# A change to a kernel

A Trainium2 kernel in raw Bass. Each change is traced through the code before it is run; then its result is given, and at the end why.

## The inputs

From the reference program:

~~~python
kernel_name = 'mk_audio_tower_d2_tok_audfeat512_r4_de65a2'
~~~

The reference program's inputs, by name, type and shape:

~~~text
x: float32 [32, 256, 7]
L0_tok_W: float32 [128, 4680]
L0_tok_b: float32 [128]
L0_attn_Wq: float32 [128, 128]
L0_attn_bq: float32 [128]
L0_attn_Wk: float32 [128, 128]
L0_attn_bk: float32 [128]
L0_ffn_Wr: float32 [128, 8]
L0_ffn_br: float32 [8]
L0_ffn_W1: float32 [8, 128, 512]
L0_ffn_b1: float32 [8, 512]
L0_ffn_W2: float32 [8, 512, 128]
L0_ffn_b2: float32 [8, 128]
L1_attn_Wq: float32 [128, 128]
L1_attn_bq: float32 [128]
L1_attn_Wk: float32 [128, 128]
L1_attn_bk: float32 [128]
L1_attn_Wv: float32 [128, 128]
L1_attn_bv: float32 [128]
L1_attn_Wo: float32 [128, 128]
L1_attn_bo: float32 [128]
L1_attn_rel_k: float32 [137, 16]
L1_attn_rel_v: float32 [137, 16]
L1_ffn_gate_w: float32 [64, 128]
L1_ffn_w1: float32 [64, 128, 64]
L1_ffn_w3: float32 [64, 128, 64]
L1_ffn_w2: float32 [64, 64, 128]
L1_ffn_sw1: float32 [128, 128]
L1_ffn_sw3: float32 [128, 128]
L1_ffn_sw2: float32 [128, 128]
~~~

## The kernel

This version passes the check below. Parts that the changes do not touch are left out, as marked.

~~~python
import concourse.bass as bass
from concourse import mybir
from contextlib import ExitStack
import numpy as np
FP32 = mybir.dt.float32
FP32R = mybir.dt.float32r
BF16 = mybir.dt.bfloat16
U32 = mybir.dt.uint32
I32 = mybir.dt.int32
ALU = mybir.AluOpType
ACT = mybir.ActivationFunctionType
AX = mybir.AxisListType
P = 128
B, T, CIN, D = 32, 256, 7, 128
# ... lines 15 to 17 left out
NT = 2 * B
# ... lines 19 to 31 left out
    def sb(self, name, shape, dt=FP32):
        return self.stack.enter_context(self.nc.sbuf_tensor(f"{self.stage}_{name}", shape, dt))
# ... lines 34 to 41 left out
        self.sb = {name: bench.sb(name, shape) for name, (shape, _) in tensors.items()}
# ... lines 43 to 79 left out
def signature_tokens(nc, K, h, stats, x_t, step_time, w_main, w_low, tok_b, consts, fuzzy, behind):
# ... lines 81 to 86 left out
    after, upto, ident = K["after"], K["upto"], K["ident"]
    early, late, narrow, c_in = consts
    with Bench(nc, "tok") as m:
# ... lines 90 to 130 left out
        acc_ready, sum_ready = m.sem("acc_ready"), m.sem("sum_ready")
# ... lines 132 to 134 left out
        h_ready, h_done = m.sem("h_ready"), m.sem("h_done")
        inc_round, inc_rest = m.sem("inc_round"), m.sem("inc_rest")
        with nc.Block() as block:
# ... lines 138 to 155 left out
            def _(dve):
# ... lines 157 to 211 left out
                def total(b, s):
                    dve.wait_ge(acc_ready, 2 * b + s + 1)
                    dve.wait_ge(q2v_ready, b + 1)
                    nc.vector.tensor_tensor(a3[:, s, :], a3_ps[:, s].rearrange("p j c -> p (j c)"), q2v[:, s, :],
                                            ALU.add).then_inc(sum_ready, 1)
                def combine(b, s, first=False):
                    dve.wait_ge(main_ready, 2 * b + s + 1)
                    if not first:
                        dve.wait_ge(inc_ready, 2 * b + s - 1)
                    nc.vector.tensor_tensor(
                        prod[:, s], main_ps[s][:].rearrange("p (c o) -> p c o", c=C),
                        vt[:, bass.ds(2 * b + s, 1), :].rearrange("p n c -> p (n c)").unsqueeze(2)
                        .to_broadcast([P, C, D]), ALU.mult).then_inc(prod_ready, 1)
                    dve.wait_ge(prod_ready, 2 * b + s + 1)
                    if s == 0 and not first:
                        dve.wait_ge(inc_round, b)
                    nc.vector.tensor_reduce(inc[:, s, :], prod[:, s].rearrange("p c o -> p o c"),
                                            AX.X, ALU.add).then_inc(inc_ready, 1)
                def finish(b):
                    dve.wait_ge(h_ready, b + 1)
# ... lines 232 to 317 left out
            def _(pool):
                vt = tile_view(v)
                def outer_q2(b, first=False):
                    pool.wait_ge(q2_ready, b + 1)
                    if not first:
                        pool.wait_ge(sum_ready, 2 * b)
# ... lines 324 to 344 left out
            def _(act):
                def rounded(b):
                    act.wait_ge(r2v_ready, b + 1)
                    nc.scalar.activation(r2v_p[0][:], r2v[:], ACT.Copy).then_inc(r2v_round, 1)
                def evacuate(b, s, first=False):
# ... lines 350 to 354 left out
                    nc.scalar.activation(feat_low[:, s], low_ps[:, s], ACT.Copy).then_inc(feat_round, 1)
                def increments(b):
                    act.wait_ge(inc_ready, 2 * b + 2)
                    if not isinstance(b, int) or b >= 1:
                        act.wait_ge(h_ready, b)
                    nc.scalar.activation(inc_p[0][:], inc[:], ACT.Copy).then_inc(inc_round, 1)
                for j in range(NA):
                    act.wait_ge(w_in[j], 16)
                    nc.scalar.activation(w_p[0][:, j, :], w[:, j, :], ACT.Copy).then_inc(w_round, 1)
                rounded(0)
                act.wait_ge(low_in, 16)
                nc.scalar.activation(w_low_h[:], w[:, NA:NA + 2, :], ACT.Copy).then_inc(w_round, 1)
# ... lines 367 to 389 left out
            def _(pe):
# ... lines 391 to 410 left out
                def turn(b, s, first=False):
# ... lines 412 to 418 left out
                    pe.wait_ge(sum_ready, 2 * b + s + 1)
# ... lines 420 to 441 left out
                def running_sum(b, first=False, ahead=3):
# ... lines 443 to 453 left out
                    last.then_inc(h_ready, 1)
# ... lines 455 to 539 left out
def one_tile(t, n):
    return t[:, bass.ds(n, 1), :].rearrange("p n k -> p (n k)")
# ... lines 542 to 547 left out
    return nc.scalar.activation(out, one_tile(h, n), ACT.Identity, bias=one_column(shift, n), scale=one_column(rstd, n))
# ... lines 549 to 564 left out
def fuzzy_attention(nc, K, h, mean, rstd, stats, weights, x_slots, no_token, tables, cleared, behind, sent, padded):
    ident = K["ident"]
# ... lines 567 to 573 left out
    with Bench(nc, "fuz") as m:
# ... lines 575 to 582 left out
        score_ps, out_ps = ([m.ps(f"{n}{j}", [P, 2, T]) for j in range(2)] for n in ("score_ps", "out_ps"))
# ... lines 584 to 593 left out
        both = [m.sb(f"both{j}", wide, BF16) for j in range(2)]
        before, chunk_sum = m.sb("before", [P, E0]), m.sb("chunk_sum", [P, E0])
# ... lines 596 to 603 left out
        (x_ready, turned, xT_ready, qk_done, qk_ready, score_done, max_ready, e_ready, inv_ready, by_ready,
         fall_ready, f_ready, fT_done, fT_ready, out_done, h_ready) = (m.sem(n) for n in (
# ... lines 606 to 620 left out
        with nc.Block(no_gpsimd_drain=True) as block:
# ... lines 622 to 630 left out
            def _(dve):
                def rows(b):
                    if b >= U:
                        dve.wait_ge(out_done, b - U + 1)
# ... lines 635 to 643 left out
                def factors(b):
# ... lines 645 to 649 left out
                    nc.vector.reciprocal(inv[r][:], total[r][:]).then_inc(inv_ready, 1)
# ... lines 651 to 661 left out
                def add(b):
                    r = b % 2
                    dve.wait_ge(out_done, b + 1)
                    dve.wait_ge(x_ready, b + 1)
                    hb = h[:, bass.ds(2 * b, 2), :]
                    nc.vector.tensor_tensor(hb, hb, out_ps[r][:, :, 0:D], ALU.add).then_inc(h_ready, 1)
                    dve.wait_ge(h_ready, b + 1)
                    for s in range(2):
                        last = nc.vector.bn_stats(one_tile(stats, 2 * b + s), one_tile(h, 2 * b + s))
                    last.then_inc(stats_ready, 1)
# ... lines 672 to 681 left out
                def choose(c):
# ... lines 683 to 697 left out
                    nc.vector.tensor_tensor(both[j][:], onehot[j][:], K["real"][:, c * CT:(c + 1) * CT].unsqueeze(2)
                                            .to_broadcast(wide), ALU.mult).then_inc(both_ready, 1)
# ... lines 700 to 749 left out
                def last_factors():
                    c = N - 1
                    mean_e, m2_e, mean_o, m2_o = (stats[:, c * CT:NT, k] for k in (1, 2, 4, 5))
                    dve.wait_ge(stats_ready, B)
# ... lines 754 to 788 left out
            def _(act):
# ... lines 790 to 800 left out
                def read_turned(b):
# ... lines 802 to 804 left out
                    nc.scalar.activation(xT[b % 2][:], turn_ps[:, 0, :], ACT.Copy).then_inc(xT_ready, 1)
# ... lines 806 to 821 left out
                def read_fT(b):
                    r = b % 2
                    act.wait_ge(fT_done, b + 1)
                    if b >= 2:
                        act.wait_ge(out_done, b - 1)
                    nc.scalar.activation(fT[r][:], fT_ps[:], ACT.Copy, scale=INV).then_inc(fT_ready, 1)
                def read_rows(c, k):
# ... lines 829 to 831 left out
                    nc.scalar.activation(yT[k][:], route_ps[:], ACT.Copy).then_inc(yT_ready, 1)
# ... lines 833 to 847 left out
            def _(pool):
                link = Chain(pool, gp)
                def factors0(c):
                    j = c % 2
                    tiles = slice(c * CT, (c + 1) * CT)
                    mean_e, m2_e, mean_o, m2_o = (stats[:, tiles, k] for k in (1, 2, 4, 5))
                    pool.wait_ge(stats_ready, (c + 1) * G)
# ... lines 855 to 872 left out
                def send(c):
# ... lines 874 to 877 left out
                    for t in range(CT):
                        if t in (3, 6):
                            pool.wait_ge(out_done, min(G * (c + 2) + 5 + t // 3, B))
# ... lines 881 to 890 left out
            def _(pe):
                def turn(b):
# ... lines 893 to 895 left out
                    for s in range(2):
                        last = nc.tensor.transpose(turn_ps[:, 0, s * P:(s + 1) * P], x[b % U][:, s, :], ident[:])
# ... lines 898 to 914 left out
                def turn_f(b):
# ... lines 916 to 919 left out
                    for s in range(2):
                        for t in range(2):
                            last = nc.tensor.transpose(fT_ps[:, t, s * P:(s + 1) * P],
                                                       f[r][:, s, t * P:(t + 1) * P], ident[:])
                    last.then_inc(fT_done, 1)
                def result(b):
# ... lines 926 to 929 left out
                    if b >= 2:
                        pe.wait_ge(h_ready, b - 1)
                    for s in range(2):
                        for t in range(2):
                            last = nc.tensor.matmul(out_ps[r][:, s, 0:D], fT[r][:, t, s * P:(s + 1) * P],
                                                    x[b % U][:, t, :], start=(t == 0), stop=(t == 1))
                    last.then_inc(out_done, 1)
                def turn_rows(c, k):
# ... lines 938 to 940 left out
                    for t in range(G):
                        last = nc.tensor.transpose(route_ps[:, t, :], y[c % NB][:, k * G + t, 0:D], ident[:])
                    last.then_inc(y_turned, 1)
                def route(c):
                    pe.wait_ge(yT_ready, 2 * c + 2)
                    pe.wait_ge(h_ready, min(G * c + 9, B))
# ... lines 947 to 952 left out
                def count(c):
                    j = c % 2
                    pe.wait_ge(both_ready, c + 1)
                    pe.wait_ge(h_ready, min(G * c + 10, B))
# ... lines 957 to 960 left out
                    for t in range(CT - 1):
                        n = CT - 1 - t
                        nc.tensor.matmul(count_ps[:, t + 1:CT, :], K["ones_b"][:],
                                         both[j][:, t:t + 1, :].to_broadcast([P, n, E0]),
                                         start=False, stop=False, skip_group_check=True)
                    nc.tensor.matmul(count_ps, K["ones_b"][:], before_b[j][:].unsqueeze(1).to_broadcast(wide),
# ... lines 967 to 988 left out
def clear_slots(x_slots, y0_rows, x1_slots, y1_rows, no_token, no_pair, zeros, cleared, cleared1, placed, eng):
    n = PER * AGAIN
    def clear(rows, count, done):
        width = PER * rows.shape[1]
        for r in range(0, count, P * n):
            eng.dma_start(rows[r:r + P * n, :].rearrange("(p k n) d -> p k (n d)", p=P, k=AGAIN),
                          zeros[:, 0:width].unsqueeze(1).to_broadcast([P, AGAIN, width])).then_inc(done, 16)
# ... lines 996 to 1001 left out
def experts_top1(nc, K, x_slots, y0_rows, tile_expert, tile_at, loaded, attention, slots_sent, padded, y_out):
    ident = K["ident"]
# ... lines 1004 to 1006 left out
    with Bench(nc, "exp0") as m:
# ... lines 1008 to 1027 left out
        with nc.Block(no_gpsimd_drain=True) as block:
# ... lines 1029 to 1068 left out
            def _(dve):
# ... lines 1070 to 1100 left out
                def attention_tables(n):
# ... lines 1102 to 1105 left out
                    if 0 <= n < 2 * (P // PIECE):
                        t, lo = ((1, 0), (0, 2 * P))[n // (P // PIECE)]
                        rows = slice(lo + n % (P // PIECE) * PIECE, lo + (n % (P // PIECE) + 1) * PIECE)
                        nc.vector.tensor_tensor(vtab[:, rows, :], vtab[:, rows, :],
                                                vends[:, t:t + 1, 0:HD].to_broadcast([P, PIECE, HD]), ALU.subtract)\
                            .then_inc(table_ready, 1)
                    if n == 2 * (P // PIECE):
                        dve.wait_ge(table_ready, n)
                        nc.vector.tensor_tensor(vends[:], vends[:], bv[:].unsqueeze(1).to_broadcast([P, 2, D]), ALU.add)
# ... lines 1115 to 1120 left out
            def _(act):
                def read_turned(i, j):
# ... lines 1123 to 1126 left out
                    nc.scalar.activation(xT[j % 2][:], turn_ps[j % 2][:, 0:P], ACT.Copy).then_inc(xT_ready, 1)
                def weights(i, j):
# ... lines 1129 to 1132 left out
                    nc.scalar.activation(w2n[j % 2][:], w2_sb[:, bass.ds(ex, 1), :].rearrange("p a n -> p (a n)"),
                                         ACT.Copy).then_inc(w2_ready, 1)
# ... lines 1135 to 1145 left out
            def _(pe):
                def turn(i, j):
# ... lines 1148 to 1151 left out
                    nc.tensor.transpose(turn_ps[j % 2][:, 0:P], x[j][:, 0:D], ident[:]).then_inc(turned, 1)
# ... lines 1153 to 1191 left out
H, HD, MAX_REL = 8, 16, 68
# ... lines 1193 to 1201 left out
VC = 2 * HD
ROW = 2048 + QUAD * HD
# ... lines 1204 to 1210 left out
def attention_weights(bench, w):
    def rows(name):
        return w[name].partition_broadcast(P)
    return Ahead(bench, {
# ... lines 1215 to 1221 left out
        "key_table": ([P, KWIN], w["rel_ktab"]), "value_table": ([P, VWIN, HD], w["rel_vtab"])})
def relative_attention(nc, K, h, mean, rstd, stats, y0_rows, o_rows, q_rows, weights, x1_slots, xT_rows, placed, y0_out, sent):
    SCALE = 1.0 / float(D) ** 0.5
    ident = K["ident"]
    with Bench(nc, "rel") as m:
        wq_sb, bq_sb, wk_sb, bk_sb, wv_sb, bv_sb, wo_sb, bo_sb, vends_sb, ktab, vtab = (
            weights.sb[n] for n in "wq bq wk bk wv bv wo bo value_ends key_table value_table".split())
        x, xT, qT = m.sb("x", [P, 2, D]), m.sb("xT", [P, T]), m.sb("qT", [P, T])
        v = [m.sb(f"v{r}", [P, 2, 2, H, VC]) for r in range(2)]
        q_head = [[m.sb(f"q_head{r}_{k}", [P, T // QUAD, H, QUAD], FP32R) for k in "hl"] for r in range(2)]
# ... lines 1232 to 1234 left out
        q_rep = m.sb("q_rep", [P, H, T // 2])
        q_pos = [m.sb(f"q_pos{r}", [P, T // (2 * QUAD), H, QUAD]) for r in range(2)]
        e = [m.sb(f"e{j}", [P, UB, T]) for j in range(2)]
# ... lines 1238 to 1246 stand in the diff
        rv_ps, o_t = t_flat[:, 0, 0:UB * QUAD * HD].rearrange("p (n c) -> p n c", n=UB), t_flat[:, 1, 0:T]
# ... lines 1248 to 1253 stand in the diff
         rv_done, rv_read, rv_out, rv_in, o_read, ot_done, ot_read, rden_ready, sum_ready, o_ready, oT_done, oT_ready,
         out_done, h_ready) = (
             m.sem(n) for n in (
                 "zeroed x_ready xT_done xT_ready q_done k_done q_ready kh_ready kl_ready qh_ready ql_ready "
                 "q_out q_in qp_ready v_done v_ready s_done max_ready e_ready t_done eT_a eT_v pv_done "
                 "rv_done rv_read rv_out rv_in o_read ot_done ot_read rden_ready sum_ready o_ready oT_done oT_ready "
                 "out_done h_ready").split())
# ... lines 1261 to 1272 left out
        both = [m.sb(f"both{j}", wide, BF16) for j in range(2)]
        before, before_b, chunk_sum = m.sb("before", [P, E1N]), m.sb("before_b", [P, E1N], BF16), m.sb("chunk_sum", [P, E1N])
# ... lines 1275 to 1283 left out
        (stats_ready, gp, rstd_ready, rows_ready, rows_turned, route_read, logit_done, top_ready, odds_ready, vec, both_ready, count_done,
         work_ready, place_ready, before_ready, share_ready, over_ready) = (m.sem(n) for n in (
             "stats_ready gp rstd_ready rows_ready rows_turned route_read logit_done top_ready odds_ready vec both_ready count_done "
# ... lines 1287 to 1298 left out
        MID = 4 * CH
        spread_n, var_n, root_n, newton_n = (m.sb(n, [P, REST]) for n in "spread_n var_n root_n newton_n".split())
# ... lines 1301 to 1306 stand in the diff
        def chunk_at(bb, lag):
            return (bb - lag) // RB if bb >= lag and (bb - lag) % RB == 0 and (bb - lag) // RB < NC1 else None
# ... lines 1309 to 1312 left out
        def have(b):
            return not isinstance(b, int) or 0 <= b < B
        def after(b, n):
            return not isinstance(b, int) or b >= n
# ... lines 1317 to 1330 left out
        def locate(engine, eng, link, q):
# ... lines 1332 to 1339 left out
            link(engine.tensor_tensor(valid[:], valid[:], K["real"][:, tiles].unsqueeze(1).to_broadcast(small), ALU.mult))
# ... lines 1341 to 1350 left out
            link(engine.tensor_tensor(share_of[:], (odds[q % 2] if late(q) else sig)[:],
                                      over[:].unsqueeze(1).to_broadcast(small), ALU.mult))
            engine.tensor_scalar(x1[n][:, :, :, SHARE_AT].rearrange("p t k -> p k t"), share_of[:],
                                 ROUTE_SCALE, None, ALU.mult).then_inc(share_ready, 1)
        with nc.Block(no_gpsimd_drain=True) as block:
            @block.sync
            def _(sp):
                def repeat_queries(b, r):
# ... lines 1359 to 1363 left out
                    if after(b, 1):
                        sp.wait_ge(qp_ready, b)
                    for f in range(2):
                        for i in range(QUAD):
                            at = 64 * f + HD * i
                            sp.dma_start(q_rep[at:at + HD],
                                         q_rows[r][:, f].rearrange("(h d) u t -> d h (u t)", d=HD)).then_inc(q_in, 16)
                def turn_rows(b, s):
# ... lines 1372 to 1378 stand in the diff
                    sp.wait_ge(rv_out, 128 * b + 64 * s + 64)
                    diagonal = bass.AP(o_rows[s].tensor, 0, [[ROW + HD, P], [QUAD * ROW, H], [1, HD]])
                    sp.dma_start(rv_tok[:, s, :].rearrange("q (h d) -> q h d", h=H), diagonal).then_inc(rv_in, 16)
# ... lines 1382 to 1384 left out
                def step(b, r):
                    if after(b, 1):
                        turn_rows(b - 1, 1)
                    turn_rows(b, 0)
                    if have(b + 2):
# ... lines 1390 to 1404 left out
                sp.wait_ge(rv_in, 16 * 2 * B)
# ... lines 1406 to 1408 left out
            def _(pe):
                def turn_x(b):
                    pe.wait_ge(x_ready, b + 1)
                    if after(b, 1):
                        pe.wait_ge(v_ready, b)
                    for s in range(2):
                        last = nc.tensor.transpose(pa[:, s * P:(s + 1) * P], x[:, s, :], ident[:])
# ... lines 1416 to 1458 left out
                def turn_e(b, u):
                    pe.wait_ge(e_ready, NU * b + u + 1)
                    if after(b, 1) or u > 0:
                        pe.wait_ge(rv_read, NU * b + u)
                    if u % 2 == 1 and (u > 1 or after(b, 1)):
                        pe.wait_ge(ot_read, 2 * b + u // 2)
# ... lines 1465 to 1470 left out
                    for t in range(2):
                        for n in range(UB):
                            last = nc.tensor.transpose(t_ps[:, t, n, :], e[u % 2][:, n, t * P:(t + 1) * P], ident[:])
                    last.then_inc(t_done, 1)
                def positions(b, u):
# ... lines 1476 to 1487 left out
                                    vtab[:, w:w + QUAD, :].rearrange("p u d -> p (u d)"),
                                    start=(t == near[0]), stop=(t == near[-1]), skip_group_check=True)
                    last.then_inc(rv_done, 1)
# ... lines 1491 to 1498 stand in the diff
                            for j in range(4):
                                hd = 4 * g + j
                                queries = eT[s][:, t].rearrange("p n (c h i) -> p h (n c) i", h=H, i=QUAD)
# ... lines 1502 to 1505 left out
                def turn_o(b, s, last=False):
                    pe.wait_ge(o_read, 2 * b + s + 1)
                    if not last:
                        pe.wait_ge(eT_v, NU * b + 2 * s + 3)
# ... lines 1510 to 1522 stand in the diff
                        pe.wait_ge(top_ready, b)
                    if b + LAG_X >= LAG_COUNT:
                        pe.wait_ge(work_ready, (b + LAG_X - LAG_COUNT) // RB + 1)
                    for t in range(2):
                        last = nc.tensor.transpose(to_turn[:, t * P:(t + 1) * P],
                                                   x1[b // RB % NX1][:, 2 * (b % RB) + t, 0, 0:D], ident[:])
# ... lines 1529 to 1535 left out
                def count(q):
# ... lines 1537 to 1539 left out
                    for t in range(CT1 - 1):
                        n = CT1 - 1 - t
                        nc.tensor.matmul(count_ps[:, t + 1:CT1, :], K["ones_b"][:],
                                         both[j][:, t:t + 1, :].to_broadcast([P, n, E1N]),
                                         start=False, stop=False, skip_group_check=True)
                    nc.tensor.matmul(count_ps, K["ones_b"][:], before_b[:].unsqueeze(1).to_broadcast(wide),
                                     start=False, stop=True, skip_group_check=True).then_inc(count_done, 1)
                def route(bb, u):
# ... lines 1548 to 1551 left out
                        if LAG_TOP <= bb < B + LAG_TOP:
                            logits(bb - LAG_TOP)
                    if u == 3 and LAG_X <= bb < B + LAG_X:
# ... lines 1555 to 1566 stand in the diff
                        content(b2, u2, r2)
# ... lines 1568 to 1574 stand in the diff
                        pe.wait_ge(eT_v, NU * b + u + 1)
                        route(b, u)
# ... lines 1577 to 1583 stand in the diff
                        project_v(b + 2)
                    if u == 3:
                        pe.wait_ge(eT_v, NU * b + u + 1)
# ... lines 1587 to 1590 left out
                    if have(b2):
# ... lines 1592 to 1603 left out
                    position_scores(0, 0, 0)
                    content(0, 1, 0)
                    position_scores(0, 1, 0)
# ... lines 1607 to 1623 stand in the diff
                    count(NC1 - 1)
                run(slot, head, tail)
            @block.scalar
            def _(act):
                def read_x(b):
                    act.wait_ge(xT_done, b + 1)
                    nc.scalar.activation(xT[:], pa, ACT.Copy).then_inc(xT_ready, 1)
                def read_k(b, r):
                    act.wait_ge(k_done, b + 1)
                    if after(b, 2):
# ... lines 1634 to 1639 left out
                def read_q(b):
                    act.wait_ge(q_done, b + 1)
                    if after(b, 1):
# ... lines 1643 to 1651 left out
                def round_queries(b, r, pairs):
                    act.wait_ge(q_ready, b + 1)
                    if after(b, 2):
                        act.wait_ge(s_done, NU * (b - 1))
                    act.wait_ge(set_up, 2)
                    for k in pairs:
                        nc.scalar.activation(of_heads(q_head[r][0], k), of_pair(0, k).bitcast(FP32), ACT.Copy)\
                            .then_inc(qh_ready, 1)
                def exps(b, u):
                    act.wait_ge(max_ready, NU * b + u + 1)
                    if after(b, 1) or u >= 2:
# ... lines 1663 to 1667 left out
                def read_eT(b, u):
                    s, n = u // 2, UB * (u % 2)
                    act.wait_ge(t_done, NU * b + u + 1)
                    if after(b, 1):
                        act.wait_ge(pv_done, 2 * b + s - 1)
                    nc.scalar.activation(eT[s][:, 0, n:n + UB], t_ps[:, 0], ACT.Copy).then_inc(eT_a, 1)
                def read_rv(b, u):
                    s, n = u // 2, UB * (u % 2)
                    act.wait_ge(rv_done, NU * b + u + 1)
                    if after(b, 1):
                        act.wait_ge(rv_out, 128 * b - 64 + 64 * s)
                    nc.scalar.activation(rv[:, s, n:n + UB, :], rv_ps, ACT.Copy).then_inc(rv_read, 1)
                def read_o(b, s):
                    act.wait_ge(pv_done, 2 * b + s + 1)
# ... lines 1682 to 1692 stand in the diff
                    if b // RB >= NX1:
                        act.wait_ge(sent[n], SENT1 * (b // RB // NX1))
                    if b == 0:
                        act.wait_ge(rows_added, NCH)
                    for t in range(2):
                        last = nc.scalar.activation(x1[n][:, t0 + t, :, 0:D],
                                                    h[:, 2 * b + t, :].unsqueeze(1).to_broadcast([P, TOPK1, D]),
# ... lines 1700 to 1702 left out
                def read_turned(b):
# ... lines 1704 to 1706 left out
                    nc.scalar.activation(turned1[b % 2][:], to_turn, ACT.Copy).then_inc(route_read, 1)
# ... lines 1708 to 1723 left out
                def slot(b, u, r):
                    if u == 0 and have(b - 1):
# ... lines 1726 to 1729 left out
                    if u == 1 and have(b + 2):
                        read_x(b + 2)
                    b1, u1 = ahead(b, u, 1)
                    if have(b1):
# ... lines 1734 to 1745 stand in the diff
                        read_k(b + 2, r)
                    if u == 2 and have(b + 2):
                        read_q(b + 2)
                    if u % 2 == 0:
                        read_rv(b, u)
                    if u == 2 and have(b + 2):
                        round_queries(b + 2, r, (0,))
                    if u == 3 and have(b + 2):
# ... lines 1754 to 1756 left out
                def head():
                    act.wait_ge(var_ready, 1)
                    nc.scalar.activation(var_f[:], var_f[:], ACT.Sqrt).then_inc(std_ready, 1)
                    nc.scalar.activation(warm[:], K["ident"][:, 0:1], ACT.Exp)
# ... lines 1761 to 1766 left out
                        round_queries(b, b, range(4) if b == 0 else (0,))
                    exps(0, 0)
                    round_queries(1, 1, (1, 2, 3))
# ... lines 1770 to 1780 stand in the diff
                run(slot, head, tail)
            @block.gpsimd
            def _(pool):
# ... lines 1784 to 1787 left out
                def factors(b):
                    j = b % 2
                    mean_e, m2_e, mean_o, m2_o = (stats[:, 2 * b:2 * b + 2, k] for k in (1, 2, 4, 5))
                    pool.wait_ge(stats_ready, 2 * b + 2)
# ... lines 1792 to 1823 left out
                def norm_rest(lo, hi):
                    mean_e, m2_e, mean_o, m2_o = (stats[:, lo:hi, k] for k in (1, 2, 4, 5))
# ... lines 1826 to 1848 left out
                def add_bias(b):
                    pool.wait_ge(x_ready, b + 1)
                    hb = h[:, 2 * b:2 * b + 2, :]
                    nc.gpsimd.tensor_tensor(hb, hb, bo_sb[:].unsqueeze(1).to_broadcast([P, 2, D]), ALU.add)\
# ... lines 1853 to 1859 left out
                for b in range(B):
                    if have(b + 2):
# ... lines 1862 to 1874 left out
            def _(dve):
# ... lines 1876 to 1879 left out
                def stats_of_rows(c):
                    dve.wait_ge(rows_added, c + 1)
                    for n in range(c * CH, (c + 1) * CH):
                        last = nc.vector.bn_stats(one_tile(stats, n), one_tile(h, n))
                    last.then_inc(rows_stats, 1)
                def first_rows():
# ... lines 1886 to 1889 left out
                    mean_e, m2_e, mean_o, m2_o = (stats[:, 0:CH, k] for k in (1, 2, 4, 5))
# ... lines 1891 to 1900 left out
                    first(nc.vector.reciprocal(rstd[:, 0:CH], var_f[:]))
                def read_x(b):
                    if after(b, 1):
# ... lines 1904 to 1910 left out
                def keys_remainder(b, r):
                    dve.wait_ge(kh_ready, b + 1)
                    if after(b, 2):
# ... lines 1914 to 1920 left out
                def queries_rest(b):
                    dve.wait_ge(q_ready, b + 1)
                    if after(b, 1):
# ... lines 1924 to 1928 left out
                def queries_remainder(b, r, pairs):
# ... lines 1930 to 1932 left out
                    if after(b, 2):
# ... lines 1934 to 1936 left out
                def position_queries(b, r):
                    dve.wait_ge(q_in, 16 * 2 * QUAD * (b + 1))
                    if after(b, 2):
                        dve.wait_ge(s_done, NU * (b - 1))
                    nc.vector.tensor_tensor(
                        q_pos[r][:], q_rep[:].rearrange("p h (g i) -> p g h i", i=QUAD),
                        mask4[:].unsqueeze(1).unsqueeze(1).to_broadcast([P, T // (2 * QUAD), H, QUAD]),
                        ALU.mult).then_inc(qp_ready, 1)
                def read_v(b, r):
                    dve.wait_ge(v_done, b + 1)
                    if after(b, 2):
                        dve.wait_ge(pv_done, 2 * b - 2)
                    heads = "p s (h d) -> p s h d"
                    for k, bias_sb in ((0, bv_sb[:].unsqueeze(1).to_broadcast([P, 2, D])), (1, vends_sb[:])):
                        last = nc.vector.tensor_tensor(
                            v[r][:, :, k, :, 0:HD], pa.rearrange("p (s h d) -> p s h d", s=2, h=H),
                            bias_sb.rearrange(heads, h=H), ALU.add)
# ... lines 1954 to 1958 left out
                def read_eT(b, u):
                    s, n = u // 2, UB * (u % 2)
                    dve.wait_ge(t_done, NU * b + u + 1)
                    if after(b, 1):
                        dve.wait_ge(pv_done, 2 * b + s - 1)
                    nc.vector.tensor_copy(eT[s][:, 1, n:n + UB], t_ps[:, 1]).then_inc(eT_v, 1)
# ... lines 1965 to 1994 stand in the diff
                    q, t0 = b // RB, 2 * (b % RB)
                    j = q % 2
# ... lines 1997 to 2005 left out
                def equal(q, k):
                    return nc.vector.tensor_tensor(onehot[k][:], rank, first_real[:, k].unsqueeze(2).to_broadcast(wide),
                                                   ALU.is_equal)
                def choose_first(q):
# ... lines 2010 to 2015 left out
                    link(nc.vector.tensor_tensor(first_real[:], first[j][:], K["real"][:, CT1 * q:CT1 * q + CT1]
                                                 .unsqueeze(1).to_broadcast(small), ALU.mult))
# ... lines 2018 to 2038 left out
                def scores(q):
# ... lines 2040 to 2043 left out
                    if not late(q):
                        link(nc.vector.tensor_scalar(sig[:], odds[q % 2][:], 1.0, None, ALU.add))
                        link(nc.vector.reciprocal(sig[:], sig[:]))
                    link(nc.vector.tensor_tensor(sums[:], of[:, 0], of[:, 1], ALU.add))
                    link(nc.vector.tensor_scalar(sums[:], sums[:], 1e-20, None, ALU.add))
                    nc.vector.reciprocal(over[:], sums[:]).then_inc(over_ready, 1)
# ... lines 2050 to 2052 left out
                def late_factors(b):
                    j = b % 2
                    mean_e, m2_e, mean_o, m2_o = (stats[:, 2 * b:2 * b + 2, k] for k in (1, 2, 4, 5))
                    dve.wait_ge(stats_ready, 2 * b + 2)
# ... lines 2057 to 2090 left out
                def slot(b, u, r):
                    b1, u1 = ahead(b, u, 1)
                    if have(b1):
                        maxima(b1, u1)
                    read_eT(b, u)
                    if u == 0:
                        if have(b + 1):
                            queries_remainder(b + 1, 1 - r, (1,))
                        if have(b - 1):
                            read_ot(b - 1, 1)
                        if have(b + 1):
# ... lines 2102 to 2112 stand in the diff
                        if have(b + 2):
                            keys_remainder(b + 2, r)
                        read_ot(b, 0)
                        if have(b + 3):
# ... lines 2117 to 2124 stand in the diff
                    if u >= 2:
                        route(b, u)
                    if b == 0 and u >= 1:
# ... lines 2128 to 2132 left out
                def head():
                    for j in range(2):
                        nc.vector.memset(e[j][:, :, L:T], 0.0)
                        nc.vector.memset(v[j][:, :, :, :, HD:VC], 1.0)
# ... lines 2137 to 2163 left out
                def tail():
                    late_factors(B - 2)
                    read_ot(B - 1, 1)
# ... lines 2167 to 2179 stand in the diff
                    choose_first(NC1 - 1)
                    choose_second(NC1 - 1)
                    weigh(NC1 - 1)
# ... lines 2183 to 2186 left out
def experts_top2(nc, K, h, x1_slots, y1_rows, xT_rows, w13, w2, sw1, sw3, sw2, slots1_sent, y_out):
    ident = K["ident"]
# ... lines 2189 to 2201 left out
    with Bench(nc, "exp1") as m:
# ... lines 2203 to 2225 left out
        with nc.Block(no_gpsimd_drain=True) as block:
# ... lines 2227 to 2281 left out
            def _(pe):
                def turn(i, j):
# ... lines 2284 to 2287 left out
                    for e in range(2):
                        for t in range(CAP // P):
                            last = nc.tensor.transpose(turn_ps[j % 2][:, e, t * P:(t + 1) * P],
                                                       x[j][:, e * (CAP // P) + t, 0:D], ident[:])
# ... lines 2292 to 2343 left out
            def _(act):
                def read_turned(i, j):
# ... lines 2346 to 2349 left out
                    nc.scalar.activation(xT[j % 2][:], turn_ps[j % 2][:], ACT.Copy).then_inc(xT_ready, 1)
# ... lines 2351 to 2356 left out
                def weighted(i, j):
# ... lines 2358 to 2361 left out
                    for t in range(CAP // P):
                        r = CAP // P + t
                        last = nc.scalar.activation(y[j][:, r, :], down_ps[1][:, t * D:(t + 1) * D], ACT.Copy,
# ... lines 2365 to 2426 left out
def add_pairs(nc, h, y1_rows, out, y1_out):
# ... lines 2428 to 2431 left out
    with Bench(nc, "final") as m:
        y = [m.sb(f"y{k}", [P, NT, D]) for k in range(TOPK1)]
        y_in = [m.sem(f"y_in{c}") for c in range(N)]
        added, h_ready, stored = m.sem("added"), m.sem("h_ready"), m.sem("stored")
        with nc.Block() as block:
            @block.sync
            def _(sp):
# ... lines 2439 to 2445 left out
                for c in range(N):
                    sp.wait_ge(h_ready, c + 1)
# ... lines 2448 to 2454 left out
            def _(dve):
                for c in range(N):
# ... lines 2457 to 2461 left out
                    nc.vector.tensor_tensor(h[:, tiles, :], h[:, tiles, :], y[1][:, tiles, :], ALU.add)\
                        .then_inc(h_ready, 1)
EARLY_NAMES = ("after", "upto", "ident", "low_part")
EARLY = len(EARLY_NAMES)
def constant_loads(nc, bench, K, tables, in_bf16):
# ... lines 2467 to 2474 left out
    def narrow(act):
        act.wait_ge(late_in, 16 * len(others))
        for name in in_bf16:
            nc.scalar.activation(K[name][:], wide[name][:], ACT.Copy)
# ... lines 2479 to 2490 left out
def shape_tables():
    f = np.float32
    p, col = np.arange(P)[:, None], np.arange(T)[None, :]
    after = (col > p).astype(f)
# ... lines 2495 to 2500 left out
    inc = {
        "after": after,
        "upto": (col >= p).astype(f),
        "ident": np.eye(P, dtype=f),
        "one": np.ones((P, 1), f),
        "after_b": after[:, :P],
# ... lines 2507 to 2517 left out
        "mask2": p // HD % 2 == np.arange(2),
        "mask4": p // HD % QUAD == np.arange(QUAD),
# ... lines 2520 to 2522 left out
def layouts(a):
# ... lines 2524 to 2531 left out
    query = np.arange(P // HD)[:, None, None] % QUAD
# ... lines 2533 to 2536 left out
    lay = {
# ... lines 2538 to 2551 left out
        "rel_vends": np.stack([np.tile(rel_v[0], H), np.tile(rel_v[2 * MAX_REL], H)]),
        "rel_ktab": rel_k[key_at, np.arange(HD)[None, :, None]].reshape(P, KWIN),
        "rel_kends": np.tile(rel_k[[0, 2 * MAX_REL]].T, (H, 1)),
# ... lines 2555 to 2576 left out
def build(nc, t, w, out):
# ... lines 2578 to 2585 left out
    with Bench(nc, "all") as m:
        h = m.sb("h", [P, NT, D])
        stats, mean, rstd = m.sb("stats", [P, NT, 6]), m.sb("mean", [P, NT]), m.sb("rstd", [P, NT])
# ... lines 2589 to 2594 left out
        K = {n: m.sb(f"k_{n}", list(a.shape), BF16 if n in in_bf16 else FP32) for n, a in t.items()}
# ... lines 2596 to 2635 left out
~~~

## The check

Each version is built for the chip and then run in the instruction-level simulator with its race detector on. The run must end, and the outputs must be finite and agree with the reference within bounds. A version can fail by a data race, a semaphore race, a deadlock, NaN or inf, wrong values, a read of memory that it has not written, or a refusal by the build. The simulator fills memory that was never written with NaN and refuses most reads of bytes that still belong to an earlier tile.

## Change 1, to the kernel above

~~~diff
--- before.py
+++ after.py
@@ -1238,9 +1238,7 @@
         neg_max = [m.sb(f"neg_max{j}", [P, UB]) for j in range(2)]
         rv = m.sb("rv", [P, 2, NBLK // 2, QUAD * HD])
         rv_tok = m.sb("rv_tok", [P, 2, D])
-        oS, o_tok = m.sb("oS", [P, 2, P]), m.sb("o_tok", [P, H, HD + 1])
-        o_sum, o_norm, rden = m.sb("o_sum", [P, H, HD]), m.sb("o_norm", [P, H, HD]), m.sb("rden", [P, H])
-        oT = m.sb("oT", [P, P])
+        oS = m.sb("oS", [P, 2, P])
         s_ps = [m.ps(f"s_ps{j}", [P, UB, T]) for j in range(2)]
         t_ps = m.ps("t_ps", [P, 2, UB, P])
         t_flat = t_ps[:].rearrange("p t n k -> p t (n k)")
@@ -1248,6 +1246,7 @@
         pa_bank, pb_bank = m.ps("pa", [P, 2 * T]), m.ps("pb", [P, 2 * T])
         pa, pb = pa_bank[:, 0:T], pb_bank[:, 0:T]
         o_ps = pb.rearrange("p (g q) -> p g q", g=2)
+        n_ps, out_ps = (b[:, T:2 * T].rearrange("p (s k) -> p s k", s=2) for b in (pb_bank, pa_bank))
         o_of = o_t.rearrange("p (h c) -> p h c", h=H)
         (zeroed, x_ready, xT_done, xT_ready, q_done, k_done, q_ready, kh_ready, kl_ready, qh_ready, ql_ready,
          q_out, q_in, qp_ready, v_done, v_ready, s_done, max_ready, e_ready, t_done, eT_a, eT_v, pv_done,
@@ -1301,6 +1300,8 @@
         k_p = [[m.sb(f"k{r}_{k}", [P, 2, T], FP32R) for k in "hl"] for r in range(2)]
         ktab_end = [m.sb(f"ktab_end{k}", [P, KWIN]) for k in range(2)]
         bk_end, kends_sb, tables_made = m.sb("bk_end", [P, 2]), weights.sb["key_ends"], m.sem("tables_made")
+        o_tok, o_sum, o_norm = (m.sb(n, [P, 2, H, w]) for n, w in (("o_tok", HD + 1), ("o_sum", HD), ("o_norm", HD)))
+        rden, oT = m.sb("rden", [P, 2, H]), m.sb("oT", [P, 2, P])
         y_in = [m.sem(f"y_in{c}") for c in range(NCH)]
         rows_added, rows_stats, first_fac, var_ready, std_ready, norm_ready = (
             m.sem(n) for n in "rows_added rows_stats first_fac var_ready std_ready norm_ready".split())
@@ -1372,7 +1373,7 @@
                     sp.wait_ge(rv_read, NU * b + 2 * s + 2)
                     for c in range(4):
                         if c == 1 and after(b, 1):
-                            sp.wait_ge(o_ready, 2 * b + s - 1)
+                            sp.wait_ge(o_ready, b)
                         to = bass.AP(o_rows[s].tensor, c * QUAD * (ROW + HD),
                                      [[ROW, 32], [BQ * (ROW + HD), NBLK // 2], [1, QUAD * HD]])
                         sp.dma_start(to, rv[32 * c:32 * c + 32, s]).then_inc(rv_out, 16)
@@ -1491,8 +1492,6 @@
                 def values(b, s, r):
                     pe.wait_ge(v_ready, b + 1)
                     if s == 1 or after(b, 1):
-                        if after(b, 1):
-                            pe.wait_ge(h_ready, 2 * b + s - 1)
                         pe.wait_ge(o_read, 2 * b + s)
                     for g in range(2):
                         for t in range(2):
@@ -1510,13 +1509,16 @@
                     for g in range(2):
                         last = nc.tensor.transpose(o_t[:, g * P:(g + 1) * P], oS[:, g, :], ident[:])
                     last.then_inc(ot_done, 1)
-                def turn_n(b, s):
-                    pe.wait_ge(o_ready, 2 * b + s + 1)
-                    nc.tensor.transpose(pb[:, 0:P], o_norm[:].rearrange("p h d -> p (h d)"), ident[:])\
-                        .then_inc(oT_done, 1)
-                def project_out(b, s):
-                    pe.wait_ge(oT_ready, 2 * b + s + 1)
-                    nc.tensor.matmul(pb[:, P:2 * P], oT[:], wo_sb[:], start=True, stop=True).then_inc(out_done, 1)
+                def turn_n(b):
+                    pe.wait_ge(o_ready, b + 1)
+                    for s in range(2):
+                        last = nc.tensor.transpose(n_ps[:, s, :], o_norm[:, s].rearrange("p h d -> p (h d)"), ident[:])
+                    last.then_inc(oT_done, 1)
+                def project_out(b):
+                    pe.wait_ge(oT_ready, b + 1)
+                    for s in range(2):
+                        last = nc.tensor.matmul(out_ps[:, s, :], oT[:, s, :], wo_sb[:], start=True, stop=True)
+                    last.then_inc(out_done, 1)
                 def turn_x1(b):
                     pe.wait_ge(rows_ready, b + 1)
                     if b >= 1:
@@ -1555,12 +1557,10 @@
                         turn_x1(bb - LAG_X)
                 def slot(b, u, r):
                     turn_e(b, u)
-                    if u == 1 and have(b - 1):
-                        project_out(b - 1, 0)
                     if u == 1 and have(b + 2):
                         turn_x(b + 2)
                     if u == 3 and have(b - 1):
-                        project_out(b - 1, 1)
+                        project_out(b - 1)
                     b2, u2 = ahead(b, u, 2)
                     r2 = r if u + 2 < NU else 1 - r
                     if have(b2):
@@ -1568,7 +1568,6 @@
                     if u == 0:
                         if have(b - 1):
                             turn_o(b - 1, 1)
-                            turn_n(b - 1, 0)
                     if u == 1:
                         if have(b + 2):
                             project_k(b + 2)
@@ -1577,7 +1576,7 @@
                     if u == 2:
                         turn_o(b, 0)
                         if have(b - 1):
-                            turn_n(b - 1, 1)
+                            turn_n(b - 1)
                         if have(b + 2):
                             project_q(b + 2)
                     if u == 3 and have(b + 2):
@@ -1607,17 +1606,14 @@
                 def tail():
                     pe.wait_ge(rv_read, NU * B)
                     turn_o(B - 1, 1, last=True)
-                    turn_n(B - 1, 0)
-                    project_out(B - 1, 0)
                     pe.wait_ge(ot_read, 2 * B)
                     logits(B - 3)
                     turn_x1(B - 2)
                     pe.wait_ge(route_read, B - 1)
                     count(NC1 - 2)
                     logits(B - 2)
-                    pe.wait_ge(h_ready, 2 * B - 1)
-                    turn_n(B - 1, 1)
-                    project_out(B - 1, 1)
+                    turn_n(B - 1)
+                    project_out(B - 1)
                     turn_x1(B - 1)
                     pe.wait_ge(route_read, B)
                     logits(B - 1)
@@ -1682,11 +1678,11 @@
                     if s == 1 or after(b, 1):
                         act.wait_ge(ot_done, 2 * b + s)
                     nc.scalar.activation(oS[:], o_ps, ACT.Copy).then_inc(o_read, 1)
-                def read_n(b, s):
-                    act.wait_ge(oT_done, 2 * b + s + 1)
-                    if s == 1 or after(b, 1):
-                        act.wait_ge(out_done, 2 * b + s)
-                    nc.scalar.activation(oT[:], pb[:, 0:P], ACT.Copy).then_inc(oT_ready, 1)
+                def read_n(b):
+                    act.wait_ge(oT_done, b + 1)
+                    if after(b, 1):
+                        act.wait_ge(out_done, b)
+                    nc.scalar.activation(oT[:], n_ps, ACT.Copy).then_inc(oT_ready, 1)
                 def rows(b):
                     n, t0 = b // RB % NX1, 2 * (b % RB)
                     act.wait_ge(rstd_ready, b + 1)
@@ -1734,12 +1730,10 @@
                         exps(b1, u1)
                     if u == 3:
                         route(b, u)
-                    if u == 0 and have(b - 1):
-                        read_n(b - 1, 0)
                     if u == 0:
                         route(b, u)
                     if u == 2 and have(b - 1):
-                        read_n(b - 1, 1)
+                        read_n(b - 1)
                     if u % 2 == 1:
                         read_rv(b, u)
                     if u == 1 and have(b + 2):
@@ -1770,11 +1764,10 @@
                     act.wait_ge(rows_added, 5)
                 def tail():
                     read_o(B - 1, 1)
-                    read_n(B - 1, 0)
                     read_odds(NC1 - 2)
                     rows(B - 2)
                     read_turned(B - 2)
-                    read_n(B - 1, 1)
+                    read_n(B - 1)
                     rows(B - 1)
                     read_turned(B - 1)
                     read_odds(NC1 - 1)
@@ -1965,30 +1958,29 @@
                 def read_ot(b, s):
                     j = 2 * b + s
                     dve.wait_ge(ot_done, j + 1)
-                    nc.vector.tensor_copy(o_tok[:], o_of[:, :, 0:HD + 1]).then_inc(ot_read, 1)
-                def combine(b, s):
-                    j = 2 * b + s
-                    dve.wait_ge(ot_read, j + 1)
-                    dve.wait_ge(rv_in, 16 * (j + 1))
-                    nc.vector.reciprocal(rden[:], o_tok[:, :, HD:HD + 1].rearrange("p k c -> p (k c)"))\
+                    nc.vector.tensor_copy(o_tok[:, s], o_of[:, :, 0:HD + 1]).then_inc(ot_read, 1)
+                def combine(b):
+                    dve.wait_ge(ot_read, 2 * b + 2)
+                    dve.wait_ge(rv_in, 32 * (b + 1))
+                    nc.vector.reciprocal(rden[:], o_tok[:, :, :, HD:HD + 1].rearrange("p s k c -> p s (k c)"))\
                         .then_inc(rden_ready, 1)
-                    nc.vector.tensor_tensor(o_sum[:], o_tok[:, :, 0:HD],
-                                            rv_tok[:, s, :].rearrange("p (h d) -> p h d", d=HD), ALU.add)\
+                    nc.vector.tensor_tensor(o_sum[:], o_tok[:, :, :, 0:HD],
+                                            rv_tok[:].rearrange("p s (h d) -> p s h d", d=HD), ALU.add)\
                         .then_inc(sum_ready, 1)
-                    dve.wait_ge(rden_ready, j + 1)
-                    dve.wait_ge(sum_ready, j + 1)
-                    if s == 1 or after(b, 1):
-                        dve.wait_ge(oT_done, j)
-                    nc.vector.tensor_tensor(o_norm[:], o_sum[:], rden[:].unsqueeze(2).to_broadcast([P, H, HD]),
+                    dve.wait_ge(rden_ready, b + 1)
+                    dve.wait_ge(sum_ready, b + 1)
+                    if after(b, 1):
+                        dve.wait_ge(oT_done, b)
+                    nc.vector.tensor_tensor(o_norm[:], o_sum[:], rden[:].unsqueeze(3).to_broadcast([P, 2, H, HD]),
                                             ALU.mult).then_inc(o_ready, 1)
-                def add_out(b, s):
-                    j = 2 * b + s
-                    dve.wait_ge(out_done, j + 1)
-                    hb = one_tile(h, j)
+                def add_out(b):
+                    dve.wait_ge(out_done, b + 1)
+                    hb = h[:, 2 * b:2 * b + 2, :]
                     dve.wait_ge(bo_ready, b + 1)
-                    nc.vector.tensor_tensor(hb, hb, pb[:, P:2 * P], ALU.add).then_inc(h_ready, 1)
-                    dve.wait_ge(h_ready, j + 1)
-                    nc.vector.bn_stats(one_tile(stats, j), hb).then_inc(stats_ready, 1)
+                    nc.vector.tensor_tensor(hb, hb, out_ps, ALU.add).then_inc(h_ready, 1)
+                    dve.wait_ge(h_ready, b + 1)
+                    for s in range(2):
+                        nc.vector.bn_stats(one_tile(stats, 2 * b + s), one_tile(h, 2 * b + s)).then_inc(stats_ready, 1)
                 link = Chain(dve, vec)
                 rank = rank_b[:].unsqueeze(1).to_broadcast(wide)
                 def best(b):
@@ -2102,11 +2094,9 @@
                             read_v(b + 1, 1 - r)
                             queries_remainder(b + 1, 1 - r, (2, 3))
                     if u == 1:
-                        if have(b - 1):
-                            add_out(b - 1, 0)
                         route(b, u)
                         if have(b - 1):
-                            combine(b - 1, 1)
+                            combine(b - 1)
                         if have(b + 1):
                             position_queries(b + 1, 1 - r)
                     if u == 2:
@@ -2117,8 +2107,7 @@
                             read_x(b + 3)
                     if u == 3:
                         if have(b - 1):
-                            add_out(b - 1, 1)
-                        combine(b, 0)
+                            add_out(b - 1)
                         if have(b + 2):
                             queries_rest(b + 2)
                             queries_remainder(b + 2, r, (0,))
@@ -2167,13 +2156,12 @@
                     best(B - 3)
                     choose_first(NC1 - 2)
                     choose_second(NC1 - 2)
-                    add_out(B - 1, 0)
-                    combine(B - 1, 1)
+                    combine(B - 1)
                     best(B - 2)
                     weigh(NC1 - 2)
                     places(NC1 - 2)
                     scores(NC1 - 2)
-                    add_out(B - 1, 1)
+                    add_out(B - 1)
                     late_factors(B - 1)
                     accumulate(NC1 - 2)
                     best(B - 1)
~~~

### Trace

1. Hunks in order.
 - `o_tok`, `o_sum`, `o_norm`, `rden`, `oT` gain an s dimension and are declared later. `n_ps` is columns T:2T of `pb_bank`; `out_ps` is columns T:2T of `pa_bank`.
 - SP `turn_rows`: `o_ready` wait 2b+s-1 becomes b.
 - PE: `values` loses its `h_ready` wait. `turn_n` and `project_out` run once per b, at u=2 and u=3. The tail follows.
 - ACT: `read_n` once per b, at u=2; the u=0 call goes.
 - DVE: `combine(b-1)` at u=1 for both halves, `add_out(b-1)` at u=3. The old `combine(b, 0)` at u=3 and `add_out(b-1, 0)` at u=1 go.

2. Shapes. `rden` [P,2,H] matches the reciprocal's `p s (k c)` view with c=1. `o_sum` and `rv_tok` are both [P,2,8,16]. `hb` is [P,2,128], as is `out_ps`, and only one input is in PSUM. `oT` and `n_ps` agree at [P,2,128]. SBUF growth is a few KiB; the total cannot be formed from what is printed.

3. Counts. `o_ready`, `oT_done`, `oT_ready`, `out_done`, `h_ready` now count one per b, and every printed wait is rescaled. `stats_ready` still gets two per b, so `dve.wait_ge(stats_ready, 2 * b + 2)` holds. `ot_read` and `rv_in` keep their old scale: `combine(b)` waits 2b+2 and 32(b+1).

4. Does any wait become circular? `combine(b-1)` on DVE at slot (b,1) needs the diagonal load of (b-1,1), issued in SP's step(b) before `turn_rows(b, 0)`. That load waits `o_ready` for b-1, so `combine(b-2)`, already past. At b=0 the wait is skipped. In the tail, `combine(B-1)` precedes `turn_n(B-1)`, `read_n(B-1)`, `project_out(B-1)`, `add_out(B-1)`. No cycle is visible.

5. SBUF reuse. `o_tok[:, 1]` is written at (b,0) and `o_tok[:, 0]` at (b,2), with `combine(b-1)` between at (b,1): it waits `ot_read` before its reads of them, and `rden_ready` and `sum_ready` after. `o_norm` is guarded by `dve.wait_ge(oT_done, b)`, `oT` by `act.wait_ge(out_done, b)`. Can `project_out(b)` overwrite `out_ps` before `add_out(b-1)` reads it? It needs `oT_ready` b+1, hence `turn_n(b)`, hence `combine(b)`, which DVE issues after `add_out(b-1)` and its `h_ready` wait. Closed.

6. Bank pb: `n_ps` shares it with `o_ps`. `turn_n(b-1)` at u=2 follows `turn_o(b, 0)`, which waited `o_read` 2b+1, so ACT has finished reading `o_ps`. `project_out(b-1)` at u=3 waits `oT_ready`, so ACT has finished with `n_ps`. Where `values` is called is left out; a call at the end of u=1 and u=3 would be clear of it.

7. Bank pa: `out_ps` shares it with `pa`, which takes x, k, q and v. `project_out(b-1)` at u=3 comes after `turn_e(b, 3)`, which waits `rv_read` 4b+3. That increment comes from `read_rv(b, 2)`, which ACT issues after `read_q(b+2)`, so the reading of q is behind it in that strict FIFO.
 Later in the same slot PE runs `project_v(b + 2)`, whose result `read_v` takes from `pa`. Meanwhile DVE at u=3 runs `nc.vector.tensor_tensor(hb, hb, out_ps, ALU.add)`. Is project_v behind `h_ready`? No printed PE line waits on `h_ready` any more; the only ones, in `values` and the tail, were removed. The body of `project_v` is left out, but it is unchanged, and formerly add_out read bank pb. The Trainium skill's PSUM page says a TensorE write and a VectorE read of one bank and quadrant collide even at disjoint columns, and that guarding goes by bank. Here nothing printed orders them, for b from 1 to B-3.

8. SP and DRAM scratch. `turn_rows(b, 0)` waits `rv_read` 4b+2, then issues the c=0 store into `o_rows[0]` before any `o_ready` wait, which stands only at `c == 1`. The previous reader of `o_rows[0]` is the diagonal load of (b-1,0). Bytes: the c=0 store covers rows ROW*(4h+i) + 16n(ROW+HD), 64 elements each; the diagonal at q=16n+i reads q(ROW+HD)+4hROW, which is the same row at offset 16i. They overlap.

9. What ordered that pair before? First, DVE ran `combine(b-1, 0)` at (b-1,3), waiting `rv_in` 16(2(b-1)+1), ahead of `read_eT(b, 1)`, on which the later rows depend. Second, ACT ran `read_n(b-1, 0)` at (b,0), behind `o_ready`, ahead of `read_rv(b, 1)`, whose increment gives `rv_read` 4b+2. Both are gone.

10. Does another chain remain? On DVE the first wait for `rv_in` of b-1 is now `combine(b-1)` at (b,1), issued after `read_eT(b, 1)`; so `read_rv(b, 1)` does not depend on it. ACT's `read_n(b-1)` is at (b,2), after `read_rv(b, 1)`. On SP, `repeat_queries(b+1)` in step(b-1) waits `qp_ready` b+1, from `position_queries(b)` at DVE (b-1,1), which follows only `combine(b-2)`. Example b=1: `turn_rows(1, 0)` waits `rv_read` 6, then stores c=0, while `combine(0)`, which waits for the load of (0,0), comes only at slot (1,1). The printed body of turn_rows has no `rv_in` wait. Some lines of `step` are left out.

11. Does sharing the SP queue order them? The DMA page of the Trainium skill says nothing orders DMAs across the 16 engines, and that the completion semaphore is the ordering. So queue order alone does not order this write after read. For s=1, `read_rv(b, 3)` follows `read_n(b-1)` at (b,2), so that half stays ordered.

12. Weighing. Values, shapes and counts hold. `add_out(b-1)` lacks an order against `project_v(b+2)` in bank pa, and the c=0 store to `o_rows[0]` lost the two chains of step 9 to the preceding diagonal load (from b=1). The scratch-row pair rests on fully printed `turn_rows` lines; the bank pair rests on an unseen body. A data race is the forecast, with a pass left possible if the detector takes same-queue DMAs as ordered and sees no bank overlap.

Verdict before the run: it fails with a data race (chance of passing: 27 in 100).

### Result

The version failed with a data race.

~~~text
PsumBankConflict: PSUM bank conflict (core 0): DVE READ(rel_pa) and the earlier PE WRITE(rel_pa) both use PSUM bank 6, partitions 0-31, and nothing orders them: the earlier instruction is PE instruction #4458 and engine DVE is only synchronized with PE instructions through #4444.
Prior Instruction I-14270 :  PE Matmult out=[dt.float32@rel_pa_set+128:[[512, 128], [1, 128]]] in=[dt.float32@attn_wv_set:[[128, 128], [1, 128]], dt.float32@rel_xT_set+128:[[256, 128], [1, 128]]] start_tensor_calc=True stop_tensor_calc=True tile_size=(128, 128) tile_position=(0, 0)  update:S[rel_v_done]++1
Current Instruction I-30251 : DVE TensorTensor wait:S[rel_bo_ready]>=1 out=[dt.float32@all_h_set:[[8192, 128], [1, 256]]] in=[dt.float32@all_h_set:[[8192, 128], [1, 256]], dt.float32@rel_pa_set+256:[[512, 128], [1, 256]]] op=AluOpType.add  update:S[rel_h_ready]++1
~~~

## Trying a fix

Step 7 found it: the prior PE write is `project_v(3)` (`rel_v_done`), the current DVE read is `add_out(0)` (`rel_bo_ready` >= 1), both in bank 6. `project_v(b + 2)` must wait for `h_ready` b. The c=0 store of steps 8 to 11 is put behind the `o_ready` wait too.

~~~diff
--- before.py
+++ after.py
@@ -1373,5 +1373,5 @@
                     sp.wait_ge(rv_read, NU * b + 2 * s + 2)
                     for c in range(4):
-                        if c == 1 and after(b, 1):
+                        if c == 0 and after(b, 1):
                             sp.wait_ge(o_ready, b)
                         to = bass.AP(o_rows[s].tensor, c * QUAD * (ROW + HD),
@@ -1581,4 +1581,6 @@
                             project_q(b + 2)
                     if u == 3 and have(b + 2):
+                        if after(b, 1):
+                            pe.wait_ge(h_ready, b)
                         project_v(b + 2)
                     if u == 3:
~~~

`h_ready` b is raised by `add_out(b - 1)`, which needs `project_out(b - 1)`, earlier in the same PE slot, and no result of `project_v(b + 2)`, so no cycle is visible. The `o_ready` wait moves ahead of one store only; `combine(b - 1)` needs loads already issued. Left over are unseen users of banks pa and pb, such as `read_k`, and the unprinted SBUF total, which the build already accepted. Chance of passing: 82 in 100.

The patched version passed the check.

The run confirms the pair in bank pa: with the `h_ready` wait ahead of `project_v(b + 2)` the check passes, though the version was not run on a chip. That hunk cures the fault and gives up overlap of `project_v` with `add_out(b - 1)`. Calling `project_v(b + 2)` before `project_out(b - 1)` might also order the pair, through `out_done`; that was not run. The `c == 0` hunk was not tested alone and may be extra order, since lines of `step` are left out.

## Why change 1 failed

The rule is in the message and in the PSUM page of the Trainium skill: two engines in one bank × quadrant must be ordered, whatever the columns. Before the change the projection went into `pb[:, P:2 * P]`, and the `h_ready` wait in `values` held back the next call of `values`, a PE write into that bank.

On a chip the outputs would be at risk where the two overlap in time: the skill page measures `PSUM_COLLISION` and wrong data for a TensorE write against a VectorE read, disjoint columns included. That is not run here.

The trace in hindsight. Step 7 decided it: `out_ps` in bank pa, `project_v(b + 2)` in the same slot, and no PE wait on `h_ready`. It rested partly on the left-out body of `project_v`; the `v_done` update in the message settles that.

Step 12 put the scratch-row pair on the firmer footing, but the run named the bank pair. Steps 8 to 11 describe a second possible fault that no run reported. The patched version orders that pair as well, with the `o_ready` wait before the c=0 store, so its pass does not show whether the wait was needed. Within one ring a later write does come after an earlier read; across the engines over which the load and the store may be spread, ring order alone does not order them. Left-out lines of `step` may order the pair, so it stays open.

To carry over. When a PSUM view is moved to another bank, list every instruction that uses that bank in the same quadrants, at any column, and find the wait or chain of waits that orders each other engine's access against it. When waits are removed along with the move, check whether one of them was the reader's only guard against the next matmul.
